# A change to a kernel

A Trainium2 kernel in Tile for eight cores. Each change is traced through the code before it is run; then its result is given, and at the end why.

## The inputs

From the reference program:

~~~python
kernel_name = 'mk_macaron_d1_jaxref_r8_9120e1'
_drawn_inputs = setup_float32
def setup_float32(seed: int=0):
    np.random.seed(seed)
    _w = jnp.asarray
    def _L0_attn_setup():
        import jax, jax.numpy as jnp
        import numpy as np
        import math
        NUM_HEADS = 16
        ROPE_BASE = 10000.0
        def _rope_cos_sin(seq_len, head_dim, dtype):
            half = head_dim // 2
            inv_freq = 1.0 / ROPE_BASE ** (jnp.arange(0, head_dim, 2, dtype=jnp.float32) / head_dim)
            t = jnp.arange(seq_len, dtype=jnp.float32)
            freqs = jnp.einsum('i,j->ij', t, inv_freq)
            cos = jnp.cos(freqs).astype(dtype)[None, None]
            sin = jnp.sin(freqs).astype(dtype)[None, None]
            return (cos, sin)
        def _apply_rope(x, cos, sin):
            half = x.shape[-1] // 2
            x1, x2 = (x[..., :half], x[..., half:])
            return jnp.concatenate([x1 * cos - x2 * sin, x2 * cos + x1 * sin], axis=-1)
        key = jax.random.key(0)
        ks = jax.random.split(key, 5)
        B, S, H = (2, 256, 256)
        scale = 1.0 / math.sqrt(H)
        return {'hidden_states': jax.random.normal(ks[0], (B, S, H), dtype=jnp.float32), 'Wq': jax.random.normal(ks[1], (H, H), dtype=jnp.float32) * scale, 'Wk': jax.random.normal(ks[2], (H, H), dtype=jnp.float32) * scale, 'Wv': jax.random.normal(ks[3], (H, H), dtype=jnp.float32) * scale, 'Wo': jax.random.normal(ks[4], (H, H), dtype=jnp.float32) * scale}
    _L0_attn_in = _L0_attn_setup()
    def _L0_ffn_setup():
        import jax, jax.numpy as jnp
        import numpy as np
        B, S, D = (2, 128, 256)
        E, F, TOP_K = (8, 176, 2)
        key = jax.random.key(0)
        k1, k2, k3, k4, k5 = jax.random.split(key, 5)
        scale = 0.02
        return {'hidden_states': jax.random.normal(k1, (B, S, D), jnp.float32), 'gate_w': jax.random.normal(k2, (E, D), jnp.float32) * scale, 'w_gate': jax.random.normal(k3, (E, D, F), jnp.float32) * scale, 'w_up': jax.random.normal(k4, (E, D, F), jnp.float32) * scale, 'w_down': jax.random.normal(k5, (E, F, D), jnp.float32) * scale}
    _L0_ffn_in = _L0_ffn_setup()
    _d = {'L0_attn_hidden_states': _L0_attn_in['hidden_states'], 'L0_attn_Wq': _L0_attn_in['Wq'], 'L0_attn_Wk': _L0_attn_in['Wk'], 'L0_attn_Wv': _L0_attn_in['Wv'], 'L0_attn_Wo': _L0_attn_in['Wo'], 'L0_ffn_gate_w': _L0_ffn_in['gate_w'], 'L0_ffn_w_gate': _L0_ffn_in['w_gate'], 'L0_ffn_w_up': _L0_ffn_in['w_up'], 'L0_ffn_w_down': _L0_ffn_in['w_down']}
    _x0 = _d['L0_attn_hidden_states']
    _d['L0_attn_hidden_states'] = jax.random.normal(jax.random.fold_in(jax.random.key(0), 1), (4, 1024, 256), dtype=_x0.dtype)
    del _x0
    return _d
def setup_float32(seed=0):
    import zlib
    import numpy as np
    out = dict(_drawn_inputs(seed))
    spreads = {}
    factors = {'L0_ffn_gate_w': 6.682,
     'L0_ffn_w_gate': 5.861,
     'L0_ffn_w_up': 5.803,
     'L0_ffn_w_down': 5.792}
    for name, (base, spread) in spreads.items():
        noise = np.random.default_rng([zlib.crc32(name.encode()), seed]).standard_normal(out[name].shape)
        drawn = base * np.exp(spread * noise) if base else spread * noise
        out[name] = jnp.asarray(drawn.astype(out[name].dtype))
    for name, factor in factors.items():
        out[name] = (out[name] * factor).astype(out[name].dtype)
    return out
def setup_inputs():
    return {k: jnp.asarray(v).astype(jnp.bfloat16) for k, v in setup_float32(0).items()}
~~~

## The kernel

This version passes the check below.

~~~python
import ml_dtypes
import numpy as np
import concourse.bass as bass
from concourse import mybir
from concourse.libnrt import (
    PhysicalAddress,
    get_dma_mask_from_physical,
    logical_to_physical_core_id,
)
F32, BF16, F16 = mybir.dt.float32, mybir.dt.bfloat16, mybir.dt.float16
AF = mybir.ActivationFunctionType
ALU = mybir.AluOpType
AX = mybir.AxisListType
NODE = 128
P = 128
D = 256
E = 8
FF = 176
J = 11
HSC = 2.0**-6
def input_shard_spec():
    return {"L0_attn_hidden_states": (("core_a", "core_b"), None, None)}
def _tables():
    inv = 1.0 / 10000.0 ** (np.arange(0, 16, 2, dtype=np.float32) / np.float32(16))
    t = (2 * np.arange(512)[None, :] + np.arange(2)[:, None]).astype(np.float32)
    dim = np.arange(P) % 16
    ang = t[:, None, :] * inv[dim % 8].astype(np.float32)[None, :, None]
    sgn = np.where(dim < 8, -1.0, 1.0)[None, :, None]
    cs = np.stack([np.cos(ang), np.sin(ang) * sgn], 2)
    cs = cs.reshape(2, P, 2, 2, 256).transpose(0, 1, 3, 2, 4)
    return np.ascontiguousarray(cs.reshape(2, P, 1024)).astype(np.float16)
def _consts():
    k = np.arange(P)[:, None]
    q = np.arange(P)[None, :]
    return np.stack([k < q, k <= q]).astype(ml_dtypes.bfloat16)
def _head_parity():
    par = (np.arange(P) // 16) % 2
    return np.stack([par == 0, par == 1], 1).astype(np.float32)
def kernel(tc, ins, outs):
    nc = tc.nc
    out = outs[0]
    x_d = ins["L0_attn_hidden_states"]
    cs_d = nc.inline_tensor(_tables(), name="rope_cs")
    cn_d = nc.inline_tensor(_consts(), name="diag_consts")
    hp_d = nc.inline_tensor(_head_parity(), name="head_parity")
    pid = nc.sync.partition_id()
    par = pid % 2
    with (
        tc.sbuf_pool(name="per", bufs=1) as per,
        tc.sbuf_pool(name="tmp", bufs=3) as tmp,
        tc.sbuf_pool(name="ptp", bufs=4) as ptp,
        tc.psum_pool(name="pS", bufs=2) as pS,
        tc.psum_pool(name="pV", bufs=1) as pV,
        tc.psum_pool(name="pG", bufs=2) as pG,
        tc.psum_pool(name="pM", bufs=1) as pM,
    ):
        def T(shape, dt, name):
            return per.tile(shape, dt, name=name)
        gw = T([E, D], BF16, "gw")
        wgl = T([P, E, 2, FF], BF16, "wgl")
        wul = T([P, E, 2, FF], BF16, "wul")
        wd = T([P, J, D], BF16, "wd")
        wraw = T([P, 4, 2, D], BF16, "wraw")
        xs = T([P, 4, D], BF16, "xs")
        cs = T([P, 2, 512], F16, "cs")
        maskT = T([P, P], BF16, "maskT")
        hp = T([P, 2], F32, "hp")
        xv = x_d.rearrange("b (s p two) d -> two p (b s) d", p=P, two=2)
        nc.scalar.dma_start(out=gw[:], in_=ins["L0_ffn_gate_w"][:, :])
        nc.scalar.dma_start(out=wgl[:], in_=ins["L0_ffn_w_gate"].rearrange("e (p k) f -> p e k f", k=2))
        for hh in range(2):
            nc.sync.dma_start(out=xs[:, 2 * hh:2 * hh + 2, :], in_=xv[bass.ds(par, 1), :, 2 * hh:2 * hh + 2, :].rearrange("o p s d -> (o p) s d"))
        nc.sync.dma_start(out=wul[:], in_=ins["L0_ffn_w_up"].rearrange("e (p k) f -> p e k f", k=2))
        nc.sync.dma_start(out=wd[:], in_=ins["L0_ffn_w_down"].rearrange("e f d -> (e f) d").rearrange("(p j) d -> p j d", j=J))
        for i, n in ((1, "Wk"), (2, "Wv"), (0, "Wq"), (3, "Wo")):
            nc.sync.dma_start(out=wraw[:, i, :, :], in_=ins["L0_attn_" + n].rearrange("(a p) h -> p a h", p=P))
        nc.sync.dma_start(out=cs[:], in_=cs_d[bass.ds(par, 1), :, :].rearrange("o p (a c) -> (o p) a c", a=2))
        nc.sync.dma_start(out=maskT[:], in_=cn_d[bass.ds(par, 1), :, :].rearrange("o p c -> (o p) c"))
        nc.sync.dma_start(out=hp[:], in_=hp_d[:, :])
        warm = T([P, 512], BF16, "warm")
        nc.vector.memset(warm[:], 0.0)
        act0 = T([P, 8], F32, "act0")
        nc.scalar.activation(act0[:], warm[:, :8], AF.Silu)
        mhalf = T([P, 2], F32, "mhalf")
        nc.gpsimd.memset(mhalf[:], -0.5)
        idf = T([P, P], F32, "idf")
        nc.gpsimd.memset(idf[:], 0.0)
        nc.gpsimd.affine_select(idf[:], idf[:], pattern=[[-1, P]], compare_op=ALU.not_equal, fill=1.0, base=0, channel_multiplier=1)
        idh = T([P, P], F16, "idh")
        nc.vector.tensor_copy(idh[:], idf[:])
        idb = T([P, 2, P], BF16, "idb")
        nc.vector.tensor_copy(idb[:, 0, :], idf[:])
        sw = idb[:, 1, :].rearrange("p (h two d) -> p h two d", two=2, d=8)
        sf = idf[:].rearrange("p (h two d) -> p h two d", two=2, d=8)
        for t in range(2):
            nc.gpsimd.tensor_copy(sw[:, :, t, :], sf[:, :, 1 - t, :])
        ones2 = T([P, 2, 32], BF16, "ones2")
        nc.gpsimd.memset(ones2[:], 0.0)
        nc.gpsimd.memset(ones2[:, 0, 0:16], 1.0)
        nc.gpsimd.memset(ones2[:, 1, 16:32], 1.0)
        kvo = [T([P, 1536], F16, f"kvo{i}") for i in range(2)]
        kvt = [T([P, 1536], F16, f"kvt{i}") for i in range(2)]
        recv = [T([P, 8, n, D], BF16, f"recv{i}") for i, n in enumerate((2, 1, 1))]
        wT = T([P, 4, 2, 2, D], BF16, "wT")
        gT = T([P, 2, E], BF16, "gT")
        wg = T([P, 2, E, FF], BF16, "wg")
        wu = T([P, 2, E, FF], BF16, "wu")
        x1 = [T([P, 2, D], F32, f"x1_{i}") for i in range(2)]
        x2 = [T([P, 2, D], F32, f"x2_{i}") for i in range(2)]
        yb = [T([P, 2, D], BF16, f"yb_{i}") for i in range(2)]
        qz = [T([P, 2, 2, 256], F16, f"qz_{i}") for i in range(2)]
        ctxT = [T([P, 2, P], F16, f"ctx_{i}") for i in range(4)]
        uid = [0]
        done = set()
        LAG = 2
        def U(shape, dt, name):
            uid[0] += 1
            return per.tile(shape, dt, name=f"{name}_u{uid[0]}")
        def small(ps, shape, dt):
            return (pM if ps == "pm" else pV).tile(shape, dt, name=ps)
        def pair_T():
            pt = pV.tile([P, 2, E], BF16, name="pv")
            for k in range(2):
                nc.tensor.transpose(pt[:, k, :], gw[:, k:D:2], idb[:E, 0, :E])
            nc.vector.tensor_copy(gT[:], pt[:])
        def weights_T():
            for i in (1, 2, 0, 3):
                ns = 2 if i < 2 else 1
                for kh in range(2):
                    pt = pV.tile([P, 2, D], F32, name="pv")
                    for a in range(2):
                        nc.tensor.matmul(pt[:, :ns, a * P:(a + 1) * P], (wraw[:, i, a, kh:D:2] if i < 3 else wraw[:, i, a, kh * P:(kh + 1) * P]),
                                         idb[:, :ns, :], start=True, stop=True, skip_group_check=True)
                    nc.scalar.copy(wT[:, i, kh, :ns, :], pt[:, :ns, :])
                    yield
        def lnorm_T(src, ns, zT, ps):
            mv = U([P, ns, 2], F32, "mv")
            for s in range(ns):
                st = U([P, 6], F32, "bst")
                nc.vector.bn_stats(st[:], src[:, s, :])
                nc.vector.bn_aggr(mv[:, s, :], st[:])
            ve = U([P, ns], F32, "ve")
            nc.vector.tensor_scalar(ve[:], mv[:, :, 1], 1e-5, None, ALU.add)
            rs = U([P, ns], F32, "rs")
            nc.gpsimd.tensor_tensor(rs[:], ve[:], mhalf[:, :ns], ALU.pow)
            yield
            z = U([P, ns, D], F16, "z")
            pt = small(ps, [P, 2, ns * P], F16)
            for s in range(ns):
                nc.vector.tensor_scalar(z[:, s, :], src[:, s, :], mv[:, s, 0:1], rs[:, s:s + 1], ALU.subtract, ALU.mult)
                for k in range(2):
                    nc.tensor.transpose(pt[:, k, s * P:(s + 1) * P], z[:, s, k:D:2], idh[:])
            nc.scalar.copy(zT[:], pt[:])
            yield
        def ffn_in(src, ns, ps="pm"):
            st8 = {}
            n = ns * P
            zT = U([P, 2, n], F16, "zT")
            wb = U([P, n], F16, "wb")
            def steps():
                yield from lnorm_T(src, ns, zT, ps)
                lp = small(ps, [P, ns, E], F32)
                for s in range(ns):
                    for k in range(2):
                        nc.tensor.matmul(lp[:, s, :], zT[:, k, s * P:(s + 1) * P], gT[:, k, :], start=k == 0, stop=k == 1)
                lg = U([P, ns, E], F32, "lg")
                nc.vector.tensor_copy(lg[:], lp[:])
                mx = U([P, ns, 8], F32, "mx")
                for s in range(ns):
                    nc.vector.max(mx[:, s, :], lg[:, s, :])
                mid = U([P, ns], F32, "mid")
                nc.vector.tensor_tensor(mid[:], mx[:, :, 0], mx[:, :, 1], ALU.add)
                nc.vector.tensor_scalar(mid[:], mid[:], -0.5, None, ALU.mult)
                tw = U([P, ns, E], F32, "tw")
                em = U([P, ns, E], F32, "em")
                for s in range(ns):
                    nc.scalar.activation(tw[:, s, :], lg[:, s, :], AF.Tanh, bias=mid[:, s:s + 1])
                    nc.vector.tensor_scalar(em[:, s, :], lg[:, s, :], mx[:, s, 1:2], None, ALU.is_ge)
                yield
                wp = small(ps, [P, n], F32)
                for s in range(ns):
                    wrep = U([P, E, 16], F16, "wrep")
                    nc.vector.scalar_tensor_tensor(wrep[:], tw[:, s, :, None].broadcast_to([P, E, 16]), 1.0, em[:, s, :, None].broadcast_to([P, E, 16]), ALU.add, ALU.mult)
                    nc.tensor.matmul(wp[:, s * P:(s + 1) * P], wrep[:].rearrange("p e c -> p (e c)"), idh[:], start=True, stop=True)
                nc.scalar.copy(wb[:], wp[:])
                yield
            return zT, wb, steps()
        def ffn_out(src, dst, ns, zT, wb, plan, tag, silu, turn=(), lag=4):
            n = ns * P
            h = tmp.tile([P, J, n], F16, name="h", bufs=2)
            dp = None
            todo = []
            def down(j):
                nonlocal dp
                if dp is None:
                    dp = pM.tile([P, ns, D], F32, name="pm")
                for s in range(ns):
                    nc.tensor.matmul(dp[:, s, :], h[:, j, s * P:(s + 1) * P], wd[:, j, :], start=j == 0 and s == 0, stop=j == J - 1, skip_group_check=True)
            j0 = step = 0
            for which, nj in plan:
                nj = min(nj, J - j0)
                if nj == 0:
                    break
                if which == "st":
                    gu = pS.tile([P, 2 * 512 // (2 * n), 2, n], F32, name="st")
                else:
                    gu = pG.tile([P, 512 // (2 * n), 2, n], F32, name="gu")
                for jj in range(nj):
                    for i, w in enumerate((wg, wu)):
                        for k in range(2):
                            nc.tensor.matmul(gu[:, jj, i, :], w[:, k, :, :].rearrange("p e f -> p (e f)").rearrange("p (c j) -> p j c", j=J)[:, j0 + jj, :], zT[:, k, :], start=k == 0, stop=k == 1, skip_group_check=True)
                yield
                w_ = 512 if which == "st" else 256
                a = tmp.tile([P, w_], F32, name=f"aa{which}{tag}")[:, :nj * n].rearrange("p (a b) -> p a b", a=nj)
                b = tmp.tile([P, w_], F16, name=f"bb{which}{tag}")[:, :nj * n].rearrange("p (a b) -> p a b", a=nj)
                if silu:
                    nc.scalar.activation(a, gu[:, :nj, 0, :], AF.Silu)
                else:
                    t = tmp.tile([P, w_], F32, name=f"th{which}{tag}")[:, :nj * n].rearrange("p (a b) -> p a b", a=nj)
                    nc.scalar.activation(t, gu[:, :nj, 0, :], AF.Tanh, scale=0.5)
                    nc.vector.scalar_tensor_tensor(a, t, 1.0, gu[:, :nj, 0, :], ALU.add, ALU.mult)
                nc.vector.scalar_tensor_tensor(b, a, HSC, gu[:, :nj, 1, :], ALU.mult, ALU.mult)
                eng = nc.vector if step in turn else nc.gpsimd
                step += 1
                eng.tensor_tensor(h[:, j0:j0 + nj, :], b, wb[:, None, :].broadcast_to([P, nj, n]), ALU.mult)
                todo += range(j0, j0 + nj)
                while len(todo) > lag:
                    down(todo.pop(0))
                j0 += nj
                yield
            yield
            for j in todo:
                down(j)
            nc.vector.scalar_tensor_tensor(dst, dp[:], (0.25 if silu else 0.125) / HSC, src, ALU.mult, ALU.add)
            yield
        def rope(which, zT, hh, dst):
            ab = U([P, 2, 512], F16, "ab")
            raw = U([P, 2, 512], F16, "raw") if hh == 0 else None
            for m in range(2):
                qp = pG.tile([P, 512], F32, name="gu")
                for i in range(2):
                    for k in range(2):
                        nc.tensor.matmul(qp[:, i * 256:(i + 1) * 256], wT[:, which, k, i, m * P:(m + 1) * P], zT[:, k, :], start=k == 0, stop=k == 1, skip_group_check=True)
                if hh == 0:
                    nc.scalar.copy(raw[:, m, :], qp[:])
                nc.vector.tensor_tensor(ab[:, m, :], qp[:] if hh else raw[:, m, :], cs[:, hh, :], ALU.mult)
            nc.vector.tensor_tensor(dst, ab[:, :, :256], ab[:, :, 256:], ALU.add)
        def qkv(hh, ps="pm"):
            zT = U([P, 2, 256], F16, "z2T")
            yield from lnorm_T(x1[hh][:], 2, zT, ps)
            rope(1, zT, hh, kvo[hh][:, :512].rearrange("p (m c) -> p m c", m=2))
            yield
            vp = small(ps, [P, 2, D], F32)
            for s in range(2):
                for k in range(2):
                    nc.tensor.matmul(vp[:, s, :], zT[:, k, s * P:(s + 1) * P], wT[:, 2, k, 0, :], start=k == 0, stop=k == 1)
            vo = kvo[hh][:, 512:].rearrange("p (g c) -> p g c", c=64)
            vi = vp[:].rearrange("p s (r c) -> p (s r) c", c=32)
            for e in range(2):
                nc.scalar.copy(vo[:, :, e * 48:e * 48 + 16], vi[:, :, e * 16:e * 16 + 16])
            yield "kv"
            qf = U([P, 2, 256], F16, "qf")
            rope(0, zT, hh, qf[:])
            for e in range(2):
                nc.vector.tensor_scalar(qz[hh][:, :, e, :], qf[:], hp[:, e:e + 1], None, ALU.mult)
            yield
        def kT(kv, m, g, kb):
            off = m * 256 + (kb % 2) * P
            return kv[kb // 2][32 * g:32 * g + 32, off:off + P]
        def vS(kv, kb, h):
            off = 512 + (kb % 2) * 512 + h * 32
            return kv[kb // 2][:, off:off + 32]
        def attention(slots):
            units = []
            for s in slots:
                old = [(kv, kb) for kb in range(s) for kv in (kvo, kvt)]
                keys = {0: [(kvo, 0), (kvt, 0)], 1: old + [(kvo, 1), (kvt, 1)], 2: old + [(kvo, 2), (kvt, 2)], 3: [(kvo, 3), (kvt, 3)] + old}[s]
                units += [(s, i == 0, i == len(keys) - 1, *key) for i, key in enumerate(keys)]
            pvs = {}
            def scores(s, kv, kb, sp, pp):
                q0 = (s % 2) * P
                st = pS.tile([P, 2, 2, 2, P], F32, name="st")
                for m in range(2):
                    for e in range(2):
                        for b in range(2):
                            g = 2 * pp + b
                            nc.tensor.matmul(st[:, b, m, e, :], kT(kv, m, g, kb), qz[s // 2][32 * g:32 * g + 32, m, e, q0:q0 + P], start=True, stop=True, skip_group_check=True)
                half = sp[:, 2 * pp:2 * pp + 2, :, :, :]
                nc.scalar.activation(half.rearrange("p a b e q -> p (a b e q)"), st[:].rearrange("p a b e q -> p (a b e q)"), AF.Exp, scale=0.25)
                if kb == s:
                    dv = half.rearrange("p a b e q -> p (a b e) q")
                    if kv is kvo:
                        nc.gpsimd.affine_select(dv, dv, pattern=[[0, 8], [1, P]], compare_op=ALU.is_ge, fill=0.0, base=0, channel_multiplier=-1)
                    else:
                        nc.vector.tensor_tensor(dv, dv, maskT[:, None, :].broadcast_to([P, 8, P]), ALU.mult)
            def context(s, first, last, kv, kb, sp):
                if first:
                    pvs[s] = pV.tile([P, 2, 2, P], F32, name="pv")
                pv = pvs[s]
                for m in range(2):
                    for e in range(2):
                        for t in range(2):
                            for g in range(4):
                                lhs = vS(kv, kb, m * 8 + 2 * g + e) if t == 0 else ones2[:, e, :]
                                nc.tensor.matmul(pv[32 * g:32 * g + 32, m, t, :], lhs, sp[:, g, m, e, :],
                                                 start=first and m + e + t == 0, stop=last and m + e + t == 3, skip_group_check=True)
                if last:
                    rden = U([P, 2, P], F32, "rden")
                    nc.vector.reciprocal(rden[:], pv[:, :, 1, :])
                    nc.vector.tensor_tensor(ctxT[s][:], pv[:, :, 0, :], rden[:], ALU.mult)
                    done.add(s)
            sps = []
            for ui, (s, first, last, kv, kb) in enumerate(units):
                sp = ptp.tile([P, 4, 2, 2, P], BF16, name="sp")
                sps.append(sp)
                for pp in range(2):
                    scores(s, kv, kb, sp, pp)
                    if pp == 0:
                        yield
                if ui >= LAG:
                    context(*units[ui - LAG], sps[ui - LAG])
                yield
            for ui in range(max(0, len(units) - LAG), len(units)):
                context(*units[ui], sps[ui])
                yield
        def outproj(s0, ns):
            op = pM.tile([P, ns, D], F32, name="pm")
            for s in range(ns):
                for m in range(2):
                    nc.tensor.matmul(op[:, s, :], ctxT[s0 + s][:, m, :], wT[:, 3, m, 0, :], start=m == 0, stop=m == 1)
            sl = slice(s0 % 2, s0 % 2 + ns)
            nc.vector.tensor_tensor(x2[s0 // 2][:, sl, :], op[:], x1[s0 // 2][:, sl, :], ALU.add)
            yield
        def step(*gens):
            for g in gens:
                next(g, None)
        def until(s, a):
            while s not in done:
                next(a)
        def run(*gens):
            for g in gens:
                for _ in g:
                    pass
        def chain(*gens):
            for g in gens:
                yield from g
        def mix(a, na, b, nb):
            for i, _ in enumerate(a):
                if i % na == na - 1:
                    for _ in range(nb):
                        next(b, None)
        phys = [[logical_to_physical_core_id(l, n, trn_type="TRN2") for l in range(NODE)] for n in range(2)]
        with tc.collective(
            replica_groups=[list(range(8))], sems=6, shared_outs=[kvt[0][:], kvt[1][:], *[r[:] for r in recv]]
        ) as cc:
            def exchange(hh):
                for arm in tc.SwitchCoreId([mybir.EngineType.Pool], n=4 * NODE):
                    ph = phys[arm.node_id_4 & 1]
                    me = ph.index(arm.pa.phys)
                    dst = ph[me ^ 1]
                    pa = PhysicalAddress.from_phys(dst)
                    cc.remote_dma(kvt[hh][:], kvo[hh][:], remote_sem=cc.sems[hh], pid=pa.pnc, routing_id=pa.rid,
                                  dma_engine_mask=get_dma_mask_from_physical(arm.pa.phys, dst))
                cc.wait_inc(cc.sems[hh], 16, acquire=[kvt[hh][:]], expected_ns=3000)
            def send_out(i, s0, ns):
                y = yb[s0 // 2][:, s0 % 2:s0 % 2 + ns, :]
                for arm in tc.SwitchCoreId([mybir.EngineType.Pool], n=4 * NODE):
                    ph = phys[arm.node_id_4 & 1]
                    me = ph.index(arm.pa.phys)
                    r, base = me % 8, me - me % 8
                    dst = ph[base]
                    pa = PhysicalAddress.from_phys(dst)
                    if r:
                        cc.remote_dma(recv[i][:, r, :, :].rearrange("p s d -> p (s d)"), y.rearrange("p s d -> p (s d)"), remote_sem=cc.sems[2 + i],
                                      pid=pa.pnc, routing_id=pa.rid, dma_engine_mask=get_dma_mask_from_physical(arm.pa.phys, dst))
                    else:
                        total = sum(bin(get_dma_mask_from_physical(ph[base + q], dst)).count("1") for q in range(1, 8))
                        cc.wait_inc(cc.sems[2 + i], total, acquire=[recv[i][:]])
                ov = out.rearrange("b (s p two) d -> b two p s d", p=P, two=2)
                with tc.If(pid == 0):
                    for r in range(8):
                        src = y if r == 0 else recv[i][:, r, :, :]
                        nc.sync.dma_start(out=ov[r // 2, r % 2, :, s0:s0 + ns, :], in_=src)
            wps = pS.tile([P, 2, 512], F32, name="st")
            z0, w0, g0 = ffn_in(xs[:, 0:2, :], 2, "pv")
            z1, w1, g1 = ffn_in(xs[:, 2:4, :], 2, "pv")
            wt = weights_T()
            with tc.manual_schedule(engines={mybir.EngineType.PE, mybir.EngineType.Activation}):
                for i in range(12):
                    nc.tensor.matmul(wps[:, i % 2, :], warm[:, :P], warm[:], start=True, stop=True, skip_group_check=True)
                pair_T()
                step(g0)
                for w, wl in ((wg, wgl), (wu, wul)):
                    nc.vector.tensor_copy(w[:, 0, :, :], wl[:, :, 0, :])
                    nc.scalar.copy(w[:, 1, :, :], wl[:, :, 1, :])
                step(g0, g0)
                f0 = ffn_out(xs[:, 0:2, :], x1[0][:], 2, z0, w0, [("st", 2), ("gu", 1), ("gu", 1)] * 3, 0, True, (2, 5), 4)
                step(f0, g0, f0)
                step(f0, f0, g1, f0, f0)
                for i in range(2):
                    nc.gpsimd.memset(kvo[i][:, 512:], 0.0)
                step(f0, f0, g1)
                step(f0, f0, g1)
                step(f0, f0, wt, g1)
                step(f0, f0, wt, f0, f0, wt)
                f1 = ffn_out(xs[:, 2:4, :], x1[1][:], 2, z1, w1, [("st", 2)] * 6, 1, True, (2, 5), 3)
                step(wt, f1, wt, f1, wt)
                run(f0)
                q0 = qkv(0, "pv")
                step(q0, f1, wt, f1, wt)
                run(wt)
                step(q0, f1, f1)
                for tok in q0:
                    if tok == "kv":
                        break
                    step(f1, f1)
                exchange(0)
                step(f1)
                run(q0)
                a0 = attention((0, 1))
                step(f1, f1, f1, f1)
                step(a0, a0)
                run(f1)
                q1 = qkv(1)
                step(a0, a0)
                for tok in q1:
                    step(a0, a0)
                    if tok == "kv":
                        break
                exchange(1)
                mix(q1, 1, a0, 2)
                until(1, a0)
                run(a0)
                a1 = attention((2, 3))
                step(a1, a1)
                run(outproj(0, 2))
                step(a1, a1)
                z2, w2, g2 = ffn_in(x2[0][:], 2)
                mix(g2, 1, a1, 1)
                f2 = ffn_out(x2[0][:], yb[0][:], 2, z2, w2, [("gu", 1)] * 11, 0, False)
                for i in range(12):
                    step(f2, f2)
                    if i % 4 != 3:
                        step(a1)
                run(f2)
                until(2, a1)
                step(a1)
                run(outproj(2, 1))
                step(a1, a1)
                z3, w3, g3 = ffn_in(x2[1][:, 0:1, :], 1)
                mix(g3, 1, a1, 1)
                f3 = ffn_out(x2[1][:, 0:1, :], yb[1][:, 0:1, :], 1, z3, w3, [("gu", 2)] * 6, 1, False)
                mix(f3, 2, a1, 1)
                run(a1)
                nc.scalar.activation(act0[:], ctxT[3][:, 0, :8], AF.Silu)
                run(outproj(3, 1))
                z4, w4, g4 = ffn_in(x2[1][:, 1:2, :], 1)
                step(g4, g4, g4)
                f4 = ffn_out(x2[1][:, 1:2, :], yb[1][:, 1:2, :], 1, z4, w4, [("st", 4), ("gu", 2), ("gu", 2), ("st", 4)], 0, True, (1, 3), 12)
                step(f4)
                run(g4)
                run(f4)
            send_out(0, 0, 2)
            send_out(1, 2, 1)
            send_out(2, 3, 1)
~~~

## The check

Each version is built for the chip and then run in the instruction-level simulator with its race detector on. The run must end, and the outputs must be finite and agree with the reference within bounds. A version can fail by a data race, a semaphore race, a deadlock, NaN or inf, wrong values, a read of memory that it has not written, or a refusal by the build. The simulator fills memory that was never written with NaN and refuses most reads of bytes that still belong to an earlier tile. Tile gives a tile its slot at its first write; tiles of one tag take their slots in the order in which the code first writes them, while other ready work may be reordered; a deadlock over slots is found when the kernel is built. The race detector takes semaphore waits and drains, with what follows from them, as order. Queue order serves between TensorE's matmuls and transposes, except in the row-tile case below; on another engine it does not order a compute instruction's write after an earlier compute instruction's read, whatever the distance. It also counts as data races, when nothing orders them, two engines on one PSUM bank and 32-partition quadrant, reads included; two matmuls from different row tiles of one tiling mode into one bank and quadrant; and two Pool instructions in which different Q7 cores both read or both write the same 16 partitions, the cores being counted from each operand's start partition. A wait on an engine's compute instruction covers its earlier compute instructions. Most reads of SBUF or PSUM bytes last written under another tensor's name are refused, padding included.

## Change 1, to the kernel above

~~~diff
--- before.py
+++ after.py
@@ -71,9 +71,9 @@
         for hh in range(2):
             nc.sync.dma_start(out=xs[:, 2 * hh:2 * hh + 2, :], in_=xv[bass.ds(par, 1), :, 2 * hh:2 * hh + 2, :].rearrange("o p s d -> (o p) s d"))
         nc.sync.dma_start(out=wul[:], in_=ins["L0_ffn_w_up"].rearrange("e (p k) f -> p e k f", k=2))
-        nc.sync.dma_start(out=wd[:], in_=ins["L0_ffn_w_down"].rearrange("e f d -> (e f) d").rearrange("(p j) d -> p j d", j=J))
         for i, n in ((1, "Wk"), (2, "Wv"), (0, "Wq"), (3, "Wo")):
             nc.sync.dma_start(out=wraw[:, i, :, :], in_=ins["L0_attn_" + n].rearrange("(a p) h -> p a h", p=P))
+        nc.sync.dma_start(out=wd[:], in_=ins["L0_ffn_w_down"].rearrange("e f d -> (e f) d").rearrange("(p j) d -> p j d", j=J))
         nc.sync.dma_start(out=cs[:], in_=cs_d[bass.ds(par, 1), :, :].rearrange("o p (a c) -> (o p) a c", a=2))
         nc.sync.dma_start(out=maskT[:], in_=cn_d[bass.ds(par, 1), :, :].rearrange("o p c -> (o p) c"))
         nc.sync.dma_start(out=hp[:], in_=hp_d[:, :])
@@ -117,7 +117,7 @@
             uid[0] += 1
             return per.tile(shape, dt, name=f"{name}_u{uid[0]}")
         def small(ps, shape, dt):
-            return (pM if ps == "pm" else pV).tile(shape, dt, name=ps)
+            return {"pm": pM, "pv": pV, "gu": pG}[ps].tile(shape, dt, name=ps)
         def pair_T():
             pt = pV.tile([P, 2, E], BF16, name="pv")
             for k in range(2):
@@ -127,7 +127,7 @@
             for i in (1, 2, 0, 3):
                 ns = 2 if i < 2 else 1
                 for kh in range(2):
-                    pt = pV.tile([P, 2, D], F32, name="pv")
+                    pt = small(("pm", "pv")[kh], [P, 2, D], F32)
                     for a in range(2):
                         nc.tensor.matmul(pt[:, :ns, a * P:(a + 1) * P], (wraw[:, i, a, kh:D:2] if i < 3 else wraw[:, i, a, kh * P:(kh + 1) * P]),
                                          idb[:, :ns, :], start=True, stop=True, skip_group_check=True)
@@ -306,8 +306,10 @@
                                                  start=first and m + e + t == 0, stop=last and m + e + t == 3, skip_group_check=True)
                 if last:
                     rden = U([P, 2, P], F32, "rden")
-                    nc.vector.reciprocal(rden[:], pv[:, :, 1, :])
-                    nc.vector.tensor_tensor(ctxT[s][:], pv[:, :, 0, :], rden[:], ALU.mult)
+                    pvs_ = U([P, 2, 2, P], F32, "pvs")
+                    nc.vector.tensor_copy(pvs_[:], pv[:])
+                    nc.vector.reciprocal(rden[:], pvs_[:, :, 1, :])
+                    nc.vector.tensor_tensor(ctxT[s][:], pvs_[:, :, 0, :], rden[:], ALU.mult)
                     done.add(s)
             sps = []
             for ui, (s, first, last, kv, kb) in enumerate(units):
@@ -323,8 +325,8 @@
             for ui in range(max(0, len(units) - LAG), len(units)):
                 context(*units[ui], sps[ui])
                 yield
-        def outproj(s0, ns):
-            op = pM.tile([P, ns, D], F32, name="pm")
+        def outproj(s0, ns, ps="pm"):
+            op = small(ps, [P, ns, D], F32)
             for s in range(ns):
                 for m in range(2):
                     nc.tensor.matmul(op[:, s, :], ctxT[s0 + s][:, m, :], wT[:, 3, m, 0, :], start=m == 0, stop=m == 1)
@@ -381,81 +383,108 @@
                     for r in range(8):
                         src = y if r == 0 else recv[i][:, r, :, :]
                         nc.sync.dma_start(out=ov[r // 2, r % 2, :, s0:s0 + ns, :], in_=src)
+            def fs(f, n=1):
+                step(*[f] * (2 * n))
             wps = pS.tile([P, 2, 512], F32, name="st")
             z0, w0, g0 = ffn_in(xs[:, 0:2, :], 2, "pv")
             z1, w1, g1 = ffn_in(xs[:, 2:4, :], 2, "pv")
             wt = weights_T()
             with tc.manual_schedule(engines={mybir.EngineType.PE, mybir.EngineType.Activation}):
-                for i in range(12):
+                for i in range(10):
                     nc.tensor.matmul(wps[:, i % 2, :], warm[:, :P], warm[:], start=True, stop=True, skip_group_check=True)
                 pair_T()
                 step(g0)
-                for w, wl in ((wg, wgl), (wu, wul)):
-                    nc.vector.tensor_copy(w[:, 0, :, :], wl[:, :, 0, :])
-                    nc.scalar.copy(w[:, 1, :, :], wl[:, :, 1, :])
+                nc.vector.tensor_copy(wg[:, 0, :, :], wgl[:, :, 0, :])
+                nc.vector.tensor_copy(wg[:, 1, :, :], wgl[:, :, 1, :])
+                nc.vector.tensor_copy(wu[:, 0, :, :], wul[:, :, 0, :])
+                nc.scalar.copy(wu[:, 1, :, :], wul[:, :, 1, :])
                 step(g0, g0)
                 f0 = ffn_out(xs[:, 0:2, :], x1[0][:], 2, z0, w0, [("st", 2), ("gu", 1), ("gu", 1)] * 3, 0, True, (2, 5), 4)
-                step(f0, g0, f0)
-                step(f0, f0, g1, f0, f0)
+                step(wt, wt, f0, g0, f0, wt, wt)
+                fs(f0)
+                step(wt, wt)
+                step(wt, wt)
+                run(wt)
+                fs(f0)
                 for i in range(2):
                     nc.gpsimd.memset(kvo[i][:, 512:], 0.0)
-                step(f0, f0, g1)
-                step(f0, f0, g1)
-                step(f0, f0, wt, g1)
-                step(f0, f0, wt, f0, f0, wt)
+                for i in range(4):
+                    step(g1)
+                    fs(f0)
+                fs(f0)
                 f1 = ffn_out(xs[:, 2:4, :], x1[1][:], 2, z1, w1, [("st", 2)] * 6, 1, True, (2, 5), 3)
-                step(wt, f1, wt, f1, wt)
+                q0 = qkv(0, "pv")
+                step(f1)
                 run(f0)
-                q0 = qkv(0, "pv")
-                step(q0, f1, wt, f1, wt)
-                run(wt)
-                step(q0, f1, f1)
-                for tok in q0:
-                    if tok == "kv":
-                        break
-                    step(f1, f1)
+                step(f1, q0)
+                fs(f1)
+                step(q0)
+                fs(f1)
+                step(q0, f1)
+                step(q0)
                 exchange(0)
                 step(f1)
                 run(q0)
-                a0 = attention((0, 1))
-                step(f1, f1, f1, f1)
-                step(a0, a0)
+                fs(f1, 2)
+                at = attention((0, 1, 2, 3))
+                q1 = qkv(1)
+                def A(n):
+                    step(*[at] * n)
+                A(2)
                 run(f1)
-                q1 = qkv(1)
-                step(a0, a0)
-                for tok in q1:
-                    step(a0, a0)
-                    if tok == "kv":
-                        break
+                step(q1)
+                A(3)
+                step(q1)
+                A(2)
+                step(q1)
+                A(1)
+                step(q1)
                 exchange(1)
-                mix(q1, 1, a0, 2)
-                until(1, a0)
-                run(a0)
-                a1 = attention((2, 3))
-                step(a1, a1)
+                A(1)
+                run(q1)
+                A(9)
                 run(outproj(0, 2))
-                step(a1, a1)
                 z2, w2, g2 = ffn_in(x2[0][:], 2)
-                mix(g2, 1, a1, 1)
-                f2 = ffn_out(x2[0][:], yb[0][:], 2, z2, w2, [("gu", 1)] * 11, 0, False)
-                for i in range(12):
-                    step(f2, f2)
-                    if i % 4 != 3:
-                        step(a1)
+                step(g2)
+                A(2)
+                step(g2)
+                A(1)
+                step(g2)
+                f2 = ffn_out(x2[0][:], yb[0][:], 2, z2, w2, [("gu", 1)] * 11, 0, False, (), 3)
+                step(f2)
+                A(1)
+                step(g2, f2)
+                for i in range(7):
+                    A(1)
+                    fs(f2)
+                A(1)
+                run(outproj(2, 1, "gu"))
+                z3, w3, g3 = ffn_in(x2[1][:, 0:1, :], 1, "gu")
+                step(g3)
+                A(1)
+                fs(f2)
+                A(1)
+                step(g3)
+                fs(f2)
+                A(1)
+                step(g3)
+                fs(f2)
+                A(1)
+                run(g3)
                 run(f2)
-                until(2, a1)
-                step(a1)
-                run(outproj(2, 1))
-                step(a1, a1)
-                z3, w3, g3 = ffn_in(x2[1][:, 0:1, :], 1)
-                mix(g3, 1, a1, 1)
+                A(1)
                 f3 = ffn_out(x2[1][:, 0:1, :], yb[1][:, 0:1, :], 1, z3, w3, [("gu", 2)] * 6, 1, False)
-                mix(f3, 2, a1, 1)
-                run(a1)
-                nc.scalar.activation(act0[:], ctxT[3][:, 0, :8], AF.Silu)
+                for i in range(3):
+                    A(1)
+                    fs(f3)
+                run(at)
+                fs(f3)
                 run(outproj(3, 1))
                 z4, w4, g4 = ffn_in(x2[1][:, 1:2, :], 1)
-                step(g4, g4, g4)
+                step(g4)
+                run(f3)
+                nc.scalar.activation(act0[:], ctxT[3][:, 0, :8], AF.Silu)
+                step(g4, g4)
                 f4 = ffn_out(x2[1][:, 1:2, :], yb[1][:, 1:2, :], 1, z4, w4, [("st", 4), ("gu", 2), ("gu", 2), ("st", 4)], 0, True, (1, 3), 12)
                 step(f4)
                 run(g4)
~~~

### Trace

1. Hunks in order.
 - The `wd` load moves behind the four `wraw` loads on the sync queue.
 - `small` becomes a table over `pM`, `pV` and `pG`.
 - `weights_T` alternates its `pt` between tags "pm" (kh=0) and "pv" (kh=1).
 - `context` copies `pv` into a new SBUF tile `pvs_` before the reciprocal and multiply.
 - `outproj` takes `ps`, default "pm".
 - The schedule is rewritten: `fs`, 10 warm-up matmuls, one `attention((0, 1, 2, 3))`, all of `wt` early, g3 and outproj(2,1) on "gu", f3 interleaved with the last attention steps and outproj(3,1).

2. Load order. `wd` and `wraw` are separate tiles, each written by its own DMAs and read later in the code. Moving one DMA past others to different bytes changes only arrival time, and Tile's dependency tracking places the waits.

3. PSUM space. "st" is [P,2,512] F32, 4 KiB, two slots: 4 banks. "pv" 1, "gu" 2, "pm" 1: total 8. New users: `pt` [P,2,256] F32 is 2 KiB, `op` [P,1,256] F32 is 1 KiB, and g3's tiles are at most 512 B. All fit one bank.

4. SBUF growth is four `pvs_` tiles of 2 KiB per partition. The fixed tiles come to about 93,000 B, the U tiles with `pvs_` to about 46,000 B, and tmp and ptp to about 61,400 B. That is near 196 KiB against about 208 KiB usable, a margin above 5 KiB.

5. `pvs_` operands: `tensor_copy` on VectorE takes one PSUM input and writes SBUF in F32. The reciprocal and multiply then read bytes that this copy wrote in full. Both ops are legal, and the name is fresh for each call through `uid`.

6. Do the "pm" tiles of `wt` meet f0's `dp`? `step(wt, wt, f0, g0, f0, wt, wt)` finishes i=1 and i=2; `step(wt, wt)` twice finishes i=0 and i=3. f0's j0 after each pair is 2, 3, 4, 6, 7, 8, 10, 11, with lag 4. `todo` first exceeds 4 at j0=6, in the first trip of `for i in range(4)`. All eight `pt` tiles have been written and copied by then, so `dp` takes a slot no later `wt` needs.

7. "pv" early on: g0's zT, lp and wp, `wt` kh=1, g1's three tiles, q0's zT and vp are each written and read inside one generator step. No two are open at once before attention.

8. f1 against f0. `step(f1)` writes an "st" tile only; f0's remaining downs run in `run(f0)`. f1 (lag 3) first calls `down` at j0=4, in the `fs(f1)` after `step(f1, q0)`, when f0's `dp` has been read. The `h` tag has two slots, one for each.

9. q0 and exchange(0). q0's steps give stats, zT, K rope, then V with "kv". The fourth `step(q0)` completes `kvo[0]`, and exchange(0) follows. f1 pairs end at j0=2, 4, 6, 8, 10, 11 before `A(2)`, and `run(f1)` closes its `dp` before q1's second step asks for "pm".

10. Attention units: s=0 has 2, s=1 has 4, s=2 has 6, s=3 has 8; 20 units of two steps plus two trailing steps, 42. Context of unit u runs at the second half of unit u+2. pvs[0] is live in steps 6–8, pvs[1] 10–16, pvs[2] 18–28, pvs[3] 30–42. These "pv" lives do not overlap.

11. Are qz[1] and kvo[1] written before their reads? Counts of A: 2, 5, 7, 8, exchange(1), 9, `run(q1)`, then 18. Unit 6, the first of s=2, is steps 13 and 14, after `run(q1)`. kvt[1] is first read in unit 11, step 23, after exchange(1). Order in the code is right.

12. outproj(0,2) comes after step 18; ctxT[1] is done at 16. It takes "pm", which q1 has released. g2 uses "pm" for zT (after A=20), lp (21) and wp (22). f2 has lag 3, so `dp` opens at j0=4, after wp has been copied out.

13. While f2 holds "pm": outproj(2,1,"gu") comes at A=30, with s=2 done at 28. g3 uses "gu" too. Each of these tiles opens and closes between complete f2 pairs, so the two "gu" slots turn over. `run(g3)` and `run(f2)` then finish, and "pm" is free before f3.

14. f3: n=128, `[("gu", 2)] * 6`, default lag 4. The loop `for i in range(3): A(1); fs(f3)` brings:
 - trip 1: j0=2, `todo` 2, no down;
 - trip 2: j0=4, `todo` 4, no down;
 - trip 3: j0=6, `todo` 6 > 4, so `down(0)` allocates `dp = pM.tile(..., name="pm")` and writes it; `down(1)` follows.

 `run(at)` spends steps 39–42. The next `fs(f3)` gives j0=8, and downs 2 and 3 run. Seven downs, 4 to 10, and the final read `nc.vector.scalar_tensor_tensor(dst, dp[:], ...)` are still to come.

15. What follows? `run(outproj(3, 1))` uses the default `ps="pm"`: `op = small(ps, [P, ns, D], F32)`, from `pM` with bufs=1. Its first matmul needs the one "pm" slot, held by f3's `dp` until its final read. That read needs downs 4–10, which come from `run(f3)`, two statements later. They are TensorE matmuls placed after outproj's matmuls.

16. Can TensorE run those downs first? The block is `tc.manual_schedule(engines={mybir.EngineType.PE, mybir.EngineType.Activation})`, which by its name keeps PE in the written order; its body is not printed. In that order, op's matmul waits for dp's release, dp's release waits for downs 4–10, and those sit behind op's matmul on PE. No other slot of the tag exists. The cycle does not depend on timing. By contrast, the printed earlier version ran `mix(f3, 2, a1, 1)` and then `run(a1)` before outproj(3,1); a1 is not short enough there to leave f3 open with "pm" wanted in between, since mix exhausts f3.

17. Remaining places: `step(g4)` computes statistics only, with no PSUM. g4's "pm" tiles and f4's `dp` come after `run(f3)`. They add no second cycle.

18. Forecast: the "pm" slot cycle between f3's open accumulation and `op` of outproj(3,1) is met at build time, on every schedule that keeps PE order. No data race, bad value or illegal operand was found ahead of it. The residual doubt is whether the manual schedule lets PE move downs 4–10 forward. A deadlock over slots is expected.

Verdict before the run: it deadlocks (chance of passing: 6 in 100).

### Result

The version deadlocked.

~~~text
concourse.bass_interp.DeadlockException: Deadlock detected!
Tile pm_3134 (needed by I-3135, InstMatmult from kernel.py::332) is waiting for a slot of tag 'pm' (without tag= or offset=, a tile's tag is its name) of pool 'pM' (bufs=1); all of that tag's slots are held by pm_2991.
If the tiles on a line above must be live at the same time, raise bufs= for their tag or give some of them another tag.
Core 0, ins I-3136, InstMatmult from kernel.py::332 deadlocked waiting for instruction I-3135, InstMatmult from kernel.py::332 to start in instruction I-3136
Core 0, ins I-3137, InstTensorTensor from kernel.py::334 deadlocked waiting for instruction I-3136, InstMatmult from kernel.py::332 to complete in instruction I-3137
Core 0, ins I-3142, InstBNStats from kernel.py::140 deadlocked waiting for instruction I-3137, InstTensorTensor from kernel.py::334 to complete in instruction I-3142
Core 0, ins I-3143, InstBNStatsAggregate from kernel.py::141 deadlocked waiting for instruction I-3142, InstBNStats from kernel.py::140 to complete in instruction I-3143
Core 0, ins I-3145, InstTensorScalarPtr from kernel.py::143 deadlocked waiting for instruction I-3143, InstBNStatsAggregate from kernel.py::141 to complete in instruction I-3145
Core 0, ins I-3147, InstTensorTensor from kernel.py::145 deadlocked waiting for instruction I-3145, InstTensorScalarPtr from kernel.py::143 to complete in instruction I-3147
Core 0, ins I-3149, InstMatmult from kernel.py::211 deadlocked waiting for instruction I-3136, InstMatmult from kernel.py::332 to start in instruction I-3149
Core 0, ins I-3150, InstMatmult from kernel.py::211 deadlocked waiting for instruction I-3149, InstMatmult from kernel.py::211 to start in instruction I-3150
Core 0, ins I-3151, InstMatmult from kernel.py::211 deadlocked waiting for instruction I-3150, InstMatmult from kernel.py::211 to start in instruction I-3151
Core 0, ins I-3152, InstMatmult from kernel.py::211 deadlocked w
~~~

## Trying a fix

Steps 14 to 16 found it. pm_3134 is outproj(3, 1)'s `op`, first written by I-3135 at line 332; pm_2991 is f3's open `dp`. One repair is to separate their slots, and outproj(2, 1) already takes "gu" for this purpose. The message is cut at its end.

~~~diff
--- before.py
+++ after.py
@@ -480,5 +480,5 @@
                 run(at)
                 fs(f3)
-                run(outproj(3, 1))
+                run(outproj(3, 1, "gu"))
                 z4, w4, g4 = ffn_in(x2[1][:, 1:2, :], 1)
                 step(g4)
~~~

At this point f3 stands after a complete pair, at j0=8, so its earlier "gu" tiles have their reads issued and a slot can turn over. The [P, 1, 256] F32 tile takes 1 KiB of a 2 KiB bank, so PSUM stays at 8 banks. g4 asks for "pm" only after `run(f3)`. The remaining risk is a race or value fault hidden so far; the recount of the other "pm", "pv" and "st" uses shows none. Chance of passing: 90 in 100.

The patched version passed the check.

The run confirms that giving `op` of `outproj(3, 1)` a "gu" slot removes the deadlock, and that no second fault in the check was hidden behind it; the patched version was not run on a chip. The patch cures the fault and takes back no line of the change. It gives up only some of the slack in the two "gu" slots, which `op` now shares with f3's gate/up tiles. The other "pm" uses need no mending.

## Why change 1 failed

A slot is released only after the last use of its tile, and a new tile of the same tag waits when all of that tag's slots are held; the message states that all of them are held here. With PE kept in the written order, matmuls written behind the waiting one cannot bring the release about. The earlier kernel was protected because `mix(f3, 2, a1, 1)` exhausts f3, so its `dp` has been read before `run(outproj(3, 1))` asks for the tag.

On a chip. The build stops while the instructions are being ordered, so no program exists and nothing reaches a chip.

The trace in hindsight. Steps 14 and 15 decided it: `dp` opens in the third trip, and `op` asks for the same single slot with seven downs outstanding.

One slip, in step 15: "two statements later". `run(f3)` is the third statement after `run(outproj(3, 1))`, behind the `ffn_in` assignment and `step(g4)`; the order is unaffected.

Step 16 leaned on the name of `tc.manual_schedule`, whose body is not printed. Its remark on how short `a1` is has no bearing, since `mix` exhausts f3 whatever the length of `a1`. The message settles the doubt about the schedule: I-3149, a gate/up matmul of `ffn_out`, waits for I-3136 to start, so PE kept the written order. The attention counts recount correctly: 42 steps, with 38 taken before `run(at)`. The pass of the patched version, which moves only `op` off the tag, bears out step 17: no second cycle follows.

To carry over. When interleaved generators are reordered under a manual PE schedule, list for each tag which tiles are still in use, open accumulators with their lag included, at every point where PE first writes another tile of that tag. If they hold all of its slots, check that at least one of them can be released without a matmul written later; with a single slot, that is the one open tile.
